# A change to a kernel

A Trainium2 kernel in raw Bass. Each change is traced through the code before it is run; then its result is given, and at the end why.

## The inputs

The reference program's inputs, by name, type and shape:

~~~text
x: float32 [16, 128, 128]
ctx_1024: float32 [16, 128, 128]
L0_attn_Wq: float32 [128, 128]
L0_attn_bq: float32 [128]
L0_attn_Wk: float32 [128, 128]
L0_attn_bk: float32 [128]
L0_attn_Wv: float32 [128, 128]
L0_attn_bv: float32 [128]
L0_attn_Wo: float32 [128, 128]
L0_attn_bo: float32 [128]
L0_xattn_Wq: float32 [128, 128]
L0_xattn_Wk: float32 [128, 128]
L0_xattn_Wv: float32 [128, 128]
L0_xattn_bv: float32 [128]
L0_xattn_Wo: float32 [128, 128]
L0_xattn_bo: float32 [128]
L0_ffn_router_w1: float32 [128, 128]
L0_ffn_router_w2: float32 [128, 16]
L0_ffn_w1: float32 [16, 128, 256]
L0_ffn_w2: float32 [16, 128, 256]
L0_ffn_w3: float32 [16, 256, 128]
~~~

## The kernel

This version passes the check below.

~~~python
import numpy as np
import concourse.bass as bass
from concourse import mybir
from contextlib import ExitStack
B, S, D = 16, 128, 128
H, HD = 16, 8
E, CAP, F = 16, 32, 256
HT = 4
NG = B // HT
MT = F // 128
EPS = 1e-5
MASKED = -1e30
RSQRT_MAGIC = 1597463007
NEWTON = 3
C_ID, C_HM, C_IOTA = 0, 128, 128 + H
C_END = C_IOTA + CAP
WQ, WK, WV, WO, XQ, XK, XV, XO, RW1 = range(9)
BV, BO, XBV, XBO = range(4)
def constants():
    c = np.zeros((128, C_END), np.float32)
    c[:, C_ID:C_ID + 128] = np.eye(128)
    p = np.arange(128)
    c[:, C_HM:C_HM + H] = (p[:, None] // HD == np.arange(H)) * np.float32(HD ** -0.5)
    c[:, C_IOTA:C_IOTA + CAP] = np.arange(CAP)
    own = np.zeros((128, HT), np.float32)
    own[p, (p // HD) % HT] = 1.0
    q, k = p[:, None], p[None, :]
    causal = np.where(k <= q, 0.0, MASKED)
    strict = np.where((k < q) | ((q == 0) & (k == 0)), 0.0, MASKED)
    return np.concatenate([c, own], 1), np.stack([np.eye(128), causal, strict], 1).astype(np.float32)
def decoder_kernel(nc, x, ctx_t, consts, masks, weights, bias_cols, bias_rows, rw2, w1, w2, w3, out):
    f32, bf16, i32 = mybir.dt.float32, mybir.dt.bfloat16, mybir.dt.int32
    ALU, ACT, AX = mybir.AluOpType, mybir.ActivationFunctionType, mybir.AxisListType
    ctx = ExitStack()
    with ctx:
        def sb(name, shape, dt=f32):
            return ctx.enter_context(nc.sbuf_tensor(name, shape, dt))
        def ps(name, shape):
            return ctx.enter_context(nc.psum_tensor(name, shape, f32))
        def sem(name):
            return ctx.enter_context(nc.semaphore(name))
        resid = sb("resid", [128, B, 128])
        kv = sb("kv", [128, 4 * B * 128])
        qt = kv[:, 0:2048].rearrange("p (b q) -> p b q", b=B)
        kt = kv[:, 2048:4096].rearrange("p (b k) -> p b k", b=B)
        vt = kv[:, 4096:6144].rearrange("p (b k) -> p b k", b=B)
        work = sb("work", [128, 8192])
        cst = sb("cst", [128, C_END + HT])
        maskf = sb("maskf", [128, 3, 128])
        ident = cst[:, C_ID:C_ID + 128]
        head_mask = cst[:, C_HM:C_HM + H]
        iota = cst[:, C_IOTA:C_IOTA + CAP]
        own = cst[:, C_END:C_END + HT]
        ident_b = sb("ident_b", [128, 128], bf16)
        mask_b = [sb(f"mask_b{i}", [128, HT, 128], bf16) for i in range(2)]
        wt = sb("wt", [128, 9, 128])
        wo_own = [sb(f"wo_own{i}", [128, HT, 128]) for i in range(2)]
        bcol = sb("bcol", [128, 2])
        brow = sb("brow", [128, 4, 128])
        rw2p = sb("rw2p", [128, 32])
        keys_bd = [work[:, 2048 * r:2048 * r + 2048].rearrange("p (h k) -> p h k", h=H) for r in range(2)]
        queries = [sb(f"queries{r}", [128, 128]) for r in range(2)]
        values = [sb(f"values{r}", [128, 128]) for r in range(2)]
        probs = [work[:, 4096 + 1024 * u:5120 + 1024 * u].rearrange("p (h k) -> p h k", h=8) for u in (0, 1)]
        probs_t = [work[:, 6144 + 512 * i:6656 + 512 * i] for i in range(4)]
        neg_max = [sb(f"neg_max{u}", [128, 8]) for u in range(2)]
        sums = [sb(f"sums{r}", [128, H]) for r in range(2)]
        rec_small = sb("rec_small", [128, H])
        rec = [sb(f"rec{r}", [128, HT, 4, 32]) for r in range(2)]
        rec_t = [sb(f"rec_t{r}", [128, HT, 128]) for r in range(2)]
        heads = [sb(f"heads{r}", [128, HT, 128]) for r in range(2)]
        bn6 = sb("bn6", [128, B, 6])
        mv = sb("mv", [128, B, 2])
        var = sb("var", [128, B])
        rs = sb("rs", [128, B])
        tmp = sb("tmp", [128, B])
        rsi = sb("rsi", [128, B], i32)
        normed4 = sb("normed4", [128, HT, 128])
        normed4_t = sb("normed4_t", [128, HT, 128])
        ctx4 = sb("ctx4", [128, HT, 128])
        hid = sb("hid", [128, HT, 128])
        hid_e = sb("hid_e", [128, HT, 128])
        lneg = sb("lneg", [128, 1])
        zsum = sb("zsum", [128, 1])
        probs_e = sb("probs_e", [128, 128])
        left = sb("left", [128, 128])
        top = sb("top", [128, CAP])
        tsum = sb("tsum", [128, 1])
        picked = sb("picked", [128, 128])
        place = sb("place", [128, 2, 128])
        ones = sb("ones", [128, 128])
        place_t = sb("place_t", [128, 2, 128])
        sel = [sb(f"sel{r}", [128, E, CAP]) for r in range(2)]
        selw = [sb(f"selw{r}", [128, E, CAP]) for r in range(2)]
        scatter = sb("scatter", [128, B, 4, 128])
        exp_in = kv[:, :].rearrange("p (e b c) -> p e b c", e=E, b=B)
        exp_out = work[:, :].rearrange("p (b m d) -> p b m d", b=B, m=4)
        exp_out_g = work[:, :].rearrange("p (g b m d) -> p g b m d", g=NG, b=HT, m=4)
        w1s = [sb(f"w1s{r}", [128, F]) for r in range(2)]
        w2s = [sb(f"w2s{r}", [128, F]) for r in range(2)]
        w3s = [sb(f"w3s{r}", [128, MT, 128]) for r in range(2)]
        gate_s = [sb(f"gate_s{m}", [128, 512]) for m in range(MT)]
        act_s = [sb(f"act_s{r}", [128, MT, 512]) for r in range(2)]
        y_s = [sb(f"y_s{r}", [128, NG, 128]) for r in range(2)]
        score_p = ps("score_p", [128, 4, HT, 128])
        turn_p = [ps(f"turn_p{i}", [128, HT, 128]) for i in range(2)]
        heads_p = ps("heads_p", [128, HT, 128])
        aux_p = ps("aux_p", [128, HT, 128])
        banks = [score_p[:, i] for i in range(4)] + [turn_p[0][:], turn_p[1][:], heads_p[:], aux_p[:]]
        s_x = sem("s_x")
        s_const = sem("s_const")
        s_ctx = sem("s_ctx")
        s_dve_const = sem("s_dve_const")
        s_pool_const = sem("s_pool_const")
        s_n4 = sem("s_n4")
        s_n4t = sem("s_n4t")
        s_n4c = sem("s_n4c")
        s_qp = sem("s_qp")
        s_kp = sem("s_kp")
        s_vp = sem("s_vp")
        s_qk_out = sem("s_qk_out")
        s_v_out = sem("s_v_out")
        s_biased = sem("s_biased")
        s_keys = sem("s_keys")
        s_q = sem("s_q")
        s_v = sem("s_v")
        s_scored = sem("s_scored")
        s_maxed = sem("s_maxed")
        s_exped = sem("s_exped")
        s_rec = sem("s_rec")
        s_rec_turned = sem("s_rec_turned")
        s_rec_copied = sem("s_rec_copied")
        s_turned = sem("s_turned")
        s_turn_copied = sem("s_turn_copied")
        s_mixed = sem("s_mixed")
        s_heads = sem("s_heads")
        s_projected = sem("s_projected")
        s_added = sem("s_added")
        s_r1 = sem("s_r1")
        s_r1e = sem("s_r1e")
        s_r1d = sem("s_r1d")
        s_r1s = sem("s_r1s")
        s_lg = sem("s_lg")
        s_lm = sem("s_lm")
        s_le = sem("s_le")
        s_place = sem("s_place")
        s_pt = sem("s_pt")
        s_pc = sem("s_pc")
        s_sel = sem("s_sel")
        s_selw = sem("s_selw")
        s_gat = sem("s_gat")
        s_gc = sem("s_gc")
        s_st = sem("s_st")
        s_sc = sem("s_sc")
        s_w = [sem(f"s_w{r}") for r in range(2)]
        s_gate = sem("s_gate")
        s_value = sem("s_value")
        s_silu = sem("s_silu")
        s_act = sem("s_act")
        s_y = sem("s_y")
        s_yc = sem("s_yc")
        s_yd = [sem(f"s_yd{r}") for r in range(2)]
        s_comb = sem("s_comb")
        s_fin = sem("s_fin")
        s_out = sem("s_out")
        CONSTS = 16 * 6
        block = ctx.enter_context(nc.Block())
        JOBS = 2 * B
        PREPS = JOBS // HT
        def at_least(n, least):
            return not isinstance(n, int) or n >= least
        def steps(engine, step, slot):
            step(0)
            with engine.Fori(1, 3) as k:
                step(k, SELF)
            step(3)
            step(4)
            with engine.Fori(5, 7) as k:
                step(k, CROSS)
            step(7)
            slot(JOBS, 0, k=PREPS)
            slot(JOBS + 1, 1, k=PREPS)
        SELF, CROSS = 0, 1
        def kind_of(n, kind):
            return kind if not isinstance(n, int) else SELF if n < B else CROSS
        @block.sync
        def _(sp):
            for g in range(NG):
                sp.dma_start(resid[:, HT * g:HT * g + HT, :],
                             x[HT * g:HT * g + HT].rearrange("b s d -> s b d")).then_inc(s_x, 16)
                if g == 0:
                    sp.dma_start(cst[:], consts).then_inc(s_const, 16)
                    sp.dma_start(wt[:], weights).then_inc(s_const, 16)
                    sp.dma_start(maskf[:], masks).then_inc(s_const, 16)
                    sp.dma_start(bcol[:], bias_cols).then_inc(s_const, 16)
                    sp.dma_start(brow[:], bias_rows).then_inc(s_const, 16)
            sp.wait_ge(s_pool_const, 1)
            sp.dma_start(rw2p[:, 0:E], rw2).then_inc(s_const, 16)
            sp.dma_start(ctx4[:], ctx_t[0]).then_inc(s_ctx, 16)
            with sp.Fori(1, NG) as g:
                sp.wait_ge(s_vp, g + NG)
                sp.dma_start(ctx4[:], ctx_t[g]).then_inc(s_ctx, 16)
            def load(e, r):
                sp.dma_start(w1s[r][:], w1[e]).then_inc(s_w[r], 16)
                sp.dma_start(w2s[r][:], w2[e]).then_inc(s_w[r], 16)
                sp.dma_start(w3s[r][:], w3[e].rearrange("(m p) d -> p m d", m=MT)).then_inc(s_w[r], 16)
            def spread(m, e4):
                e = m * 4 + e4
                sp.wait_ge(s_yc, e + 1)
                for b4 in range(HT):
                    dst = exp_out_g[CAP * e4:CAP * e4 + CAP, :, b4, m, :]
                    sp.dma_start(dst, y_s[e4 % 2][CAP * b4:CAP * b4 + CAP, :, :]).then_inc(s_yd[e4 % 2], 16)
            load(0, 0)
            load(1, 1)
            with sp.Fori(0, E // 4 - 1) as m:
                for e4 in range(4):
                    spread(m, e4)
                    load(m * 4 + e4 + 2, e4 % 2)
            for e4 in range(4):
                spread(E // 4 - 1, e4)
                if e4 < 2:
                    load(E - 2 + e4, e4 % 2)
            for g in range(NG):
                sp.wait_ge(s_fin, HT * (g + 1))
                sp.dma_start(out[HT * g:HT * g + HT].rearrange("b s d -> s b d"),
                             resid[:, HT * g:HT * g + HT, :]).then_inc(s_out, 16)
            sp.wait_ge(s_out, 16 * NG)
        @block.tensor
        def _(pe):
            pe.wait_ge(s_const, CONSTS)
            def piece(q, i, kind, bank):
                wq, wk, wv = (WQ, WK, WV) if kind == SELF else (XQ, XK, XV)
                source = normed4_t if kind == SELF else ctx4
                if i == 0:
                    pe.wait_ge(s_n4, q + 1)
                    for b in range(HT):
                        last = nc.tensor.transpose(bank[:, b, :], normed4[:, b, :], ident)
                    last.then_inc(s_n4t, 1)
                elif i == 1:
                    pe.wait_ge(s_n4c, q + 1)
                    nc.tensor.matmul(bank, wt[:, wq, :], normed4_t[:], start=True, stop=True).then_inc(s_qp, 1)
                elif i == 2:
                    if kind == CROSS:
                        pe.wait_ge(s_ctx, q * 16 - 16 * (NG - 1))
                    nc.tensor.matmul(bank, wt[:, wk, :], source[:], start=True, stop=True).then_inc(s_kp, 1)
                else:
                    for b in range(HT):
                        last = nc.tensor.matmul(bank[:, b, :], source[:, b, :], wt[:, wv, :], start=True, stop=True)
                    last.then_inc(s_vp, 1)
            for i in range(4):
                piece(0, i, SELF, banks[i])
            pe.wait_ge(s_dve_const, 1)
            def score(n, r, u, kind):
                if at_least(n, 1):
                    pe.wait_ge(s_exped, n * 2 + u - 1)
                elif u == 0:
                    pe.wait_ge(s_qk_out, 2)
                    pe.wait_ge(s_v_out, 1)
                if u == 0:
                    pe.wait_ge(s_keys, n + 1)
                    pe.wait_ge(s_q, n + 1)
                for i in (2 * u, 2 * u + 1):
                    nc.tensor.matmul(score_p[:, i], ident_b[:], mask_b[kind][:], start=True, stop=False)
                    last = nc.tensor.matmul(score_p[:, i], queries[r][:], keys_bd[r][:, HT * i:HT * i + HT, :],
                                            start=False, stop=True)
                last.then_inc(s_scored, 1)
            def turn(n, g):
                if g % 2 == 0:
                    pe.wait_ge(s_exped, n * 2 + g // 2 + 1)
                if at_least(n, 1) or g >= 2:
                    pe.wait_ge(s_turn_copied, n * 4 + g - 1)
                for j in range(HT):
                    last = nc.tensor.transpose(turn_p[g % 2][:, j, :], probs[g // 2][:, HT * (g % 2) + j, :], ident)
                last.then_inc(s_turned, 1)
            def mix(n, r, g):
                if g == 0:
                    pe.wait_ge(s_v, n + 1)
                    if at_least(n, 1):
                        pe.wait_ge(s_added, n)
                pe.wait_ge(s_turn_copied, n * 4 + g + 1)
                rows = slice(32 * g, 32 * g + 32)
                last = nc.tensor.matmul(heads_p[rows], values[r][:, rows], probs_t[g], start=True, stop=True)
                if g == 3:
                    last.then_inc(s_mixed, 1)
            def turn_rec(n, r, i, q):
                pe.wait_ge(s_rec, n + 1)
                if isinstance(n, int) and n >= HT * (PREPS - 1):
                    pe.wait_ge(s_rec_copied, n)
                    i = None
                if i == 0:
                    pe.wait_ge(s_n4c, q + 1)
                elif i == 3:
                    pe.wait_ge(s_v_out, q + 1)
                elif i is not None:
                    pe.wait_ge(s_qk_out, q * 2 + i)
                for j in range(HT):
                    last = nc.tensor.transpose(aux_p[:, j, :], rec[r][:, j].rearrange("p g w -> p (g w)"), ident)
                last.then_inc(s_rec_turned, 1)
            def project(n, r, kind):
                pe.wait_ge(s_heads, n + 1)
                for j in range(HT):
                    last = nc.tensor.matmul(heads_p[:, 0, :], heads[r][:, j, :], wo_own[kind][:, j, :],
                                            start=(j == 0), stop=(j == HT - 1))
                last.then_inc(s_projected, 1)
            def slot(n, b, kind=None, prep=None, k=None):
                r = b % 2
                has, has1, has2 = not isinstance(n, int) or n < JOBS, at_least(n, 1) and (not isinstance(n, int) or n <= JOBS), at_least(n, 2)
                if has:
                    score(n, r, 0, kind_of(n, kind))
                if has2:
                    project(n - 2, r, kind_of(n - 2 if isinstance(n, int) else n, kind))
                if has1:
                    turn(n - 1, 0)
                    turn(n - 1, 1)
                    mix(n - 1, 1 - r, 0)
                if has:
                    score(n, r, 1, kind_of(n, kind))
                if has1:
                    turn_rec(n - 1, 1 - r, (b - 1) % HT, k if b == 0 else k + 1)
                    mix(n - 1, 1 - r, 1)
                    turn(n - 1, 2)
                    turn(n - 1, 3)
                    mix(n - 1, 1 - r, 2)
                if prep is not None:
                    if has1:
                        pe.wait_ge(s_rec_copied, n)
                    piece(prep[0], b, prep[1], aux_p[:])
                if has1:
                    mix(n - 1, 1 - r, 3)
            def step(k, kind=None):
                for b in range(HT):
                    n = k * HT + b
                    prep = None if isinstance(k, int) and k == PREPS - 1 else (k + 1, kind_of((k + 1) * HT if isinstance(k, int) else k, kind))
                    slot(n, b, kind, prep, k)
            steps(pe, step, slot)
            pe.wait_ge(s_added, JOBS)
            with pe.Fori(0, NG) as g:
                pe.wait_ge(s_n4, g + PREPS + 1)
                for b in range(HT):
                    last = nc.tensor.transpose(banks[0][:, b, :], normed4[:, b, :], ident)
                last.then_inc(s_n4t, 1)
                pe.wait_ge(s_n4c, g + PREPS + 1)
                nc.tensor.matmul(banks[1], wt[:, RW1, :], normed4_t[:], start=True, stop=True).then_inc(s_r1, 1)
                pe.wait_ge(s_r1s, g + 1)
                for b in range(HT):
                    last = nc.tensor.matmul(banks[2][32 * b:32 * b + 32, 0, :], rw2p[:], hid[:, b, :], start=True, stop=True)
                last.then_inc(s_lg, 1)
                pe.wait_ge(s_place, g + 1)
                for i in range(2):
                    last = nc.tensor.transpose(banks[3][:, i, :], place[:, i, :], ident)
                last.then_inc(s_pt, 1)
                for b in range(HT):
                    pe.wait_ge(s_sel, g * HT + b + 1)
                    if b < 2:
                        pe.wait_ge(s_gc, g * HT)
                        pe.wait_ge(s_sc, g * HT)
                    else:
                        pe.wait_ge(s_gc, g * HT + b - 1)
                        pe.wait_ge(s_sc, g * HT + b - 1)
                    nc.tensor.matmul(banks[4 + b % 2], normed4[:, b, :], sel[b % 2][:], start=True, stop=True).then_inc(s_gat, 1)
                    pe.wait_ge(s_selw, g * HT + b + 1)
                    for m in range(4):
                        last = nc.tensor.transpose(banks[6 + b % 2][:, m, :], selw[b % 2][:, 4 * m:4 * m + 4, :], ident)
                    last.then_inc(s_st, 1)
            def gate_value(e, e4):
                r = e4 % 2
                pe.wait_ge(s_w[r], (e - e4) * 24 + 48 * (e4 // 2 + 1))
                for m in range(MT):
                    if not (isinstance(e, int) and e == 0):
                        pe.wait_ge(s_act, e * MT + m - 1)
                    cols = slice(128 * m, 128 * m + 128)
                    nc.tensor.matmul(banks[m], w1s[r][:, cols], exp_in[:, e], start=True, stop=True).then_inc(s_gate, 1)
                    nc.tensor.matmul(banks[2 + m], w2s[r][:, cols], exp_in[:, e], start=True, stop=True).then_inc(s_value, 1)
            def outputs(e, e4):
                r = e4 % 2
                pe.wait_ge(s_act, e * MT + MT)
                if not (isinstance(e, int) and e < 2):
                    pe.wait_ge(s_yc, e - 1)
                for g in range(NG):
                    for m in range(MT):
                        last = nc.tensor.matmul(banks[4 + r][:, g, :], act_s[r][:, m, 128 * g:128 * g + 128],
                                                w3s[r][:, m, :], start=(m == 0), stop=(m == MT - 1))
                last.then_inc(s_y, 1)
            pe.wait_ge(s_gc, B)
            gate_value(0, 0)
            for e4 in range(3):
                gate_value(e4 + 1, e4 + 1)
                outputs(e4, e4)
            with pe.Fori(1, E // 4) as m4:
                for e4 in range(4):
                    gate_value(m4 * 4 + e4, e4)
                    outputs(m4 * 4 + e4 - 1, (e4 + 3) % 4)
            outputs(E - 1, 3)
            for r in range(2):
                pe.wait_ge(s_yd[r], 16 * HT * E // 2)
            pe.wait_ge(s_sc, B)
            pe.wait_ge(s_act, E * MT)
            for b in range(B):
                if b >= 4:
                    pe.wait_ge(s_fin, b - 3)
                for m in range(4):
                    last = nc.tensor.matmul(banks[b % 4][:, 0, :], scatter[:, b, m, :], exp_out[:, b, m, :],
                                            start=(m == 0), stop=(m == 3))
                last.then_inc(s_comb, 1)
        @block.scalar
        def _(act):
            act.wait_ge(s_const, CONSTS)
            def piece(q, i, kind, bank):
                group = (q if kind == SELF else q - NG) * HT
                if i == 0:
                    act.wait_ge(s_n4t, q + 1)
                    if at_least(q, 1):
                        act.wait_ge(s_qp, q)
                        act.wait_ge(s_vp, q)
                    nc.scalar.copy(normed4_t[:], bank).then_inc(s_n4c, 1)
                elif i in (1, 2):
                    act.wait_ge((s_qp, s_kp)[i - 1], q + 1)
                    out = (qt, kt)[i - 1][:, bass.ds(group, HT), :]
                    if kind == SELF:
                        last = nc.scalar.activation(out, bank, ACT.Identity, bias=bcol[:, i - 1:i])
                    else:
                        last = nc.scalar.copy(out, bank)
                    last.then_inc(s_qk_out, 1)
            for i in range(3):
                piece(0, i, SELF, banks[i])
            def exps(n, r, u):
                act.wait_ge(s_maxed, n * 2 + u + 1)
                if at_least(n, 1):
                    act.wait_ge(s_turned, n * 4 + 2 * u - 2)
                if at_least(n, 2) and u == 0:
                    act.wait_ge(s_rec, n - 1)
                for h in range(8):
                    last = nc.scalar.activation(probs[u][:, h, :], score_p[:, 2 * u + h // HT, h % HT, :], ACT.Exp,
                                                bias=neg_max[u][:, h:h + 1], accum_out=sums[r][:, 8 * u + h:8 * u + h + 1])
                last.then_inc(s_exped, 1)
            def slot(n, b, kind=None, prep=None, k=None):
                if not isinstance(n, int) or n < JOBS:
                    exps(n, b % 2, 0)
                if at_least(n, 1) and (not isinstance(n, int) or n <= JOBS):
                    act.wait_ge(s_rec_turned, n)
                    if at_least(n, 3):
                        act.wait_ge(s_heads, n - 2)
                    nc.scalar.copy(rec_t[1 - b % 2][:], aux_p[:]).then_inc(s_rec_copied, 1)
                if not isinstance(n, int) or n < JOBS:
                    if prep is not None and b < 3:
                        piece(prep[0], b, prep[1], aux_p[:])
                    exps(n, b % 2, 1)
            def step(k, kind=None):
                for b in range(HT):
                    prep = None if isinstance(k, int) and k == PREPS - 1 else (k + 1, kind_of((k + 1) * HT if isinstance(k, int) else k, kind))
                    slot(k * HT + b, b, kind, prep, k)
            steps(act, step, slot)
            with act.Fori(0, NG) as g:
                act.wait_ge(s_n4t, g + PREPS + 1)
                nc.scalar.copy(normed4_t[:], banks[0]).then_inc(s_n4c, 1)
                act.wait_ge(s_r1, g + 1)
                nc.scalar.activation(hid_e[:], banks[1], ACT.Exp, scale=-1.0).then_inc(s_r1e, 1)
                act.wait_ge(s_lm, g + 1)
                nc.scalar.activation(probs_e[:], banks[2][:, 0, :], ACT.Exp, bias=lneg[:], accum_out=zsum[:]).then_inc(s_le, 1)
                act.wait_ge(s_pt, g + 1)
                nc.scalar.copy(place_t[:], banks[3][:, 0:2, :]).then_inc(s_pc, 1)
                for b in range(HT):
                    act.wait_ge(s_gat, g * HT + b + 1)
                    nc.scalar.copy(exp_in[:, :, g * HT + b, :],
                                   banks[4 + b % 2].rearrange("p a b -> p (a b)").rearrange("p (e c) -> p e c", e=E)
                                   ).then_inc(s_gc, 1)
            def silu(e):
                for m in range(MT):
                    act.wait_ge(s_gate, e * MT + m + 1)
                    if not (isinstance(e, int) and e == 0):
                        act.wait_ge(s_act, e * MT + m - 1)
                    nc.scalar.activation(gate_s[m][:], banks[m], ACT.Silu).then_inc(s_silu, 1)
            def copy_out(e, e4):
                act.wait_ge(s_y, e + 1)
                if not (isinstance(e, int) and e < 2):
                    act.wait_ge(s_yd[e4 % 2], (e - e4) * 8 * HT + 16 * HT * (e4 // 2))
                nc.scalar.copy(y_s[e4 % 2][:], banks[4 + e4 % 2]).then_inc(s_yc, 1)
            silu(0)
            for e4 in range(3):
                silu(e4 + 1)
                copy_out(e4, e4)
            with act.Fori(1, E // 4) as m4:
                for e4 in range(4):
                    silu(m4 * 4 + e4)
                    if e4 == 0:
                        act.wait_ge(s_y, m4 * 4)
                        act.wait_ge(s_yd[1], m4 * 32 * HT - 16 * HT)
                        nc.scalar.copy(y_s[1][:], banks[5]).then_inc(s_yc, 1)
                    else:
                        copy_out(m4 * 4 + e4 - 1, e4 - 1)
            copy_out(E - 1, 3)
        @block.gpsimd
        def _(pool):
            nc.gpsimd.memset(rw2p[:], 0.0).then_inc(s_pool_const, 1)
            nc.gpsimd.memset(ones[:], 1.0).then_inc(s_pool_const, 1)
            def add_bias(q, kind):
                pool.wait_ge(s_n4, q + 1)
                group = resid[:, bass.ds((q if kind == SELF else q - NG) * HT, HT), :]
                row = brow[:, BO if kind == SELF else XBO, :].unsqueeze(1).broadcast_to([128, HT, 128])
                nc.gpsimd.tensor_tensor(group, group, row, ALU.add).then_inc(s_biased, 1)
            def fetch(n, r, kind, q=None):
                batch = n if kind == SELF else n - B
                if q is not None:
                    pool.wait_ge(s_qk_out, q * 2 + 2)
                if at_least(n, 2):
                    pool.wait_ge(s_scored, n * 2 - 2)
                nc.gpsimd.tensor_tensor(keys_bd[r], kt[:, batch, :].unsqueeze(1).broadcast_to([128, H, 128]),
                                        head_mask.unsqueeze(2).broadcast_to([128, H, 128]), ALU.mult
                                        ).then_inc(s_keys, 1)
                nc.gpsimd.tensor_copy(queries[r][:], qt[:, batch, :]).then_inc(s_q, 1)
            def fetch_values(n, r, kind, q=None):
                if q is not None:
                    pool.wait_ge(s_v_out, q + 1)
                if at_least(n, 2):
                    pool.wait_ge(s_mixed, n - 1)
                nc.gpsimd.tensor_copy(values[r][:], vt[:, n if kind == SELF else n - B, :]).then_inc(s_v, 1)
            pool.wait_ge(s_const, CONSTS)
            fetch(0, 0, SELF, 0)
            add_bias(0, SELF)
            def step(k, kind=None):
                last_step = isinstance(k, int) and k == PREPS - 1
                for b in range(HT):
                    n = k * HT + b
                    fetch_values(n, b % 2, kind_of(n, kind), k if b == 0 else None)
                    if not (last_step and b == 3):
                        fetch(n + 1, (b + 1) % 2, kind_of(n + 1 if isinstance(n, int) else n, kind), k + 1 if b == 3 else None)
                    if b == 1 and not last_step:
                        add_bias(k + 1, kind_of((k + 1) * HT if isinstance(k, int) else k, kind))
            def no_slot(n, b, k):
                pass
            steps(pool, step, no_slot)
            with pool.Fori(0, NG) as g:
                for b in range(HT):
                    pool.wait_ge(s_sel, g * HT + b + 1)
                    if b >= 2:
                        pool.wait_ge(s_st, g * HT + b - 1)
                    else:
                        pool.wait_ge(s_st, g * HT)
                    nc.gpsimd.tensor_tensor(selw[b % 2][:], sel[b % 2][:],
                                            place_t[:, 1, 32 * b:32 * b + E].unsqueeze(2).broadcast_to([128, E, CAP]),
                                            ALU.mult).then_inc(s_selw, 1)
        @block.vector
        def _(dve):
            def stats(first, col):
                for i in range(HT):
                    nc.vector.bn_stats(bn6[:, col + i, :], resid[:, first + i, :])
                dve.drain()
                for i in range(HT):
                    nc.vector.bn_aggr(mv[:, col + i, :], bn6[:, col + i, :])
            def rsqrt(cols):
                v, y, w, i = var[:, cols], rs[:, cols], tmp[:, cols], rsi[:, cols]
                dve.drain()
                nc.vector.tensor_scalar(v, mv[:, cols, 1], EPS, None, ALU.add)
                dve.drain()
                nc.vector.tensor_scalar(i, v.bitcast(i32), 1, None, ALU.logical_shift_right)
                dve.drain()
                nc.vector.tensor_scalar(y.bitcast(i32), i, -1.0, float(RSQRT_MAGIC), ALU.mult, ALU.add)
                for _ in range(NEWTON):
                    dve.drain()
                    nc.vector.tensor_tensor(w, y, y, ALU.mult)
                    dve.drain()
                    nc.vector.scalar_tensor_tensor(w, w, -0.5, v, ALU.mult, ALU.mult)
                    dve.drain()
                    nc.vector.scalar_tensor_tensor(y, w, 1.5, y, ALU.add, ALU.mult)
                dve.drain()
            def normalise(first, col, count):
                if not (isinstance(count, int) and count == 0):
                    dve.wait_ge(s_n4t, count)
                for b in range(HT):
                    last = nc.vector.tensor_scalar(normed4[:, b, :], resid[:, first + b, :], mv[:, bass.ds(col + b, 1), 0],
                                                   rs[:, bass.ds(col + b, 1)], ALU.subtract, ALU.mult)
                last.then_inc(s_n4, 1)
            dve.wait_ge(s_const, CONSTS)
            nc.vector.tensor_copy(ident_b[:], maskf[:, 0, :])
            for i in range(2):
                nc.vector.tensor_copy(mask_b[i][:], maskf[:, 1 + i, :].unsqueeze(1).broadcast_to([128, HT, 128]))
            for i, w in enumerate((WO, XO)):
                last = nc.vector.tensor_tensor(wo_own[i][:], wt[:, w, :].unsqueeze(1).broadcast_to([128, HT, 128]),
                                               own.unsqueeze(2).broadcast_to([128, HT, 128]), ALU.mult)
            last.then_inc(s_dve_const, 1)
            for g in range(NG):
                dve.wait_ge(s_x, g * 16 + 16)
                stats(g * HT, g * HT)
            rsqrt(slice(0, B))
            normalise(0, 0, 0)
            def values_out(q, kind, bank):
                dve.wait_ge(s_vp, q + 1)
                group = (q if kind == SELF else q - NG) * HT
                row = brow[:, BV if kind == SELF else XBV, :].unsqueeze(1).broadcast_to([128, HT, 128])
                return nc.vector.tensor_tensor(vt[:, bass.ds(group, HT), :], bank, row, ALU.add).then_inc(s_v_out, 1)
            values_out(0, SELF, banks[3])
            def maximum(n, u):
                dve.wait_ge(s_scored, n * 2 + u + 1)
                nc.vector.tensor_reduce(neg_max[u][:], score_p[:, 2 * u:2 * u + 2].rearrange("p a h k -> p (a h) k"),
                                        AX.X, ALU.max, negate=True).then_inc(s_maxed, 1)
            def copy_turned(n, g):
                dve.wait_ge(s_turned, n * 4 + g + 1)
                nc.vector.tensor_copy(probs_t[g], turn_p[g % 2][:].rearrange("p a b -> p (a b)")).then_inc(s_turn_copied, 1)
            def slot(n, b, kind=None, prep=None, k=None):
                r = b % 2
                has, has1, has2 = not isinstance(n, int) or n < JOBS, at_least(n, 1) and (not isinstance(n, int) or n <= JOBS), at_least(n, 2)
                if has:
                    maximum(n, 0)
                if prep is not None and b == 0:
                    q, to = prep
                    if to == CROSS:
                        dve.drain()
                        stats((q - NG) * HT, 0)
                        rsqrt(slice(0, HT))
                        normalise((q - NG) * HT, 0, q)
                    else:
                        normalise(q * HT, q * HT, q)
                if has2:
                    dve.wait_ge(s_projected, n - 1)
                    batch = n - 2 if kind_of(n - 2 if isinstance(n, int) else n, kind) == SELF else n - 2 - B
                    if b == 2:
                        dve.wait_ge(s_biased, k + 1)
                    nc.vector.tensor_tensor(resid[:, batch, :], heads_p[:, 0, :], resid[:, batch, :], ALU.add).then_inc(s_added, 1)
                if has1:
                    copy_turned(n - 1, 0)
                    copy_turned(n - 1, 1)
                if has:
                    maximum(n, 1)
                if has1:
                    dve.wait_ge(s_exped, n * 2)
                    if at_least(n, 3):
                        dve.wait_ge(s_rec_turned, n - 2)
                    nc.vector.reciprocal(rec_small[:], sums[1 - r][:])
                    dve.drain()
                    nc.vector.tensor_copy(rec[1 - r][:], rec_small[:].rearrange("p (g j) -> p j g", j=HT).unsqueeze(3)
                                          .broadcast_to([128, HT, 4, 32])).then_inc(s_rec, 1)
                    copy_turned(n - 1, 2)
                    copy_turned(n - 1, 3)
                if prep is not None and b == 3:
                    values_out(prep[0], prep[1], aux_p[:])
                if has1:
                    dve.wait_ge(s_mixed, n)
                    dve.wait_ge(s_rec_copied, n)
                    nc.vector.tensor_tensor(heads[1 - r][:], heads_p[:], rec_t[1 - r][:], ALU.mult).then_inc(s_heads, 1)
            def step(k, kind=None):
                for b in range(HT):
                    prep = None if isinstance(k, int) and k == PREPS - 1 else (k + 1, kind_of((k + 1) * HT if isinstance(k, int) else k, kind))
                    slot(k * HT + b, b, kind, prep, k)
            steps(dve, step, slot)
            dve.wait_ge(s_added, JOBS)
            dve.wait_ge(s_pool_const, 2)
            with dve.Fori(0, NG) as g:
                dve.wait_ge(s_gat, g * HT)
                stats(g * HT, 0)
                rsqrt(slice(0, HT))
                normalise(g * HT, 0, g + PREPS)
                dve.wait_ge(s_r1e, g + 1)
                nc.vector.tensor_scalar(hid_e[:], hid_e[:], 1.0, None, ALU.add).then_inc(s_r1d, 1)
                dve.wait_ge(s_r1d, g * 2 + 1)
                nc.vector.reciprocal(hid_e[:], hid_e[:]).then_inc(s_r1d, 1)
                dve.wait_ge(s_r1d, g * 2 + 2)
                nc.vector.tensor_tensor(hid[:], hid_e[:], banks[1], ALU.mult).then_inc(s_r1s, 1)
                dve.wait_ge(s_lg, g + 1)
                nc.vector.tensor_reduce(lneg[:], banks[2][:, 0, :], AX.X, ALU.max, negate=True).then_inc(s_lm, 1)
                dve.wait_ge(s_le, g + 1)
                nc.vector.tensor_copy(left[:], probs_e[:])
                for i in range(CAP // 8):
                    dve.drain()
                    nc.vector.max(top[:, 8 * i:8 * i + 8], left[:])
                    dve.drain()
                    nc.vector.match_replace(left[:], top[:, 8 * i:8 * i + 8], left[:], -1.0)
                dve.drain()
                nc.vector.tensor_scalar(picked[:], left[:], 0.0, None, ALU.is_lt)
                nc.vector.reduce_sum(tsum[:], top[:], AX.X)
                dve.drain()
                nc.vector.tensor_tensor_scan(left[:], ones[:], picked[:], 0.0, ALU.mult, ALU.add)
                nc.vector.scalar_tensor_tensor(tsum[:], zsum[:], 1e-9, tsum[:], ALU.mult, ALU.add)
                dve.drain()
                nc.vector.tensor_tensor(place[:, 0, :], left[:], picked[:], ALU.mult)
                nc.vector.reciprocal(tsum[:], tsum[:])
                dve.drain()
                nc.vector.tensor_scalar(place[:, 0, :], place[:, 0, :], -1.0, None, ALU.add)
                nc.vector.scalar_tensor_tensor(place[:, 1, :], probs_e[:], tsum[:, 0:1], picked[:], ALU.mult, ALU.mult).then_inc(s_place, 1)
                dve.wait_ge(s_pc, g + 1)
                def select(b):
                    if b >= 2:
                        dve.wait_ge(s_selw, g * HT + b - 1)
                        dve.wait_ge(s_gat, g * HT + b - 1)
                    else:
                        dve.wait_ge(s_selw, g * HT)
                        dve.wait_ge(s_gat, g * HT)
                    nc.vector.tensor_tensor(sel[b % 2][:], place_t[:, 0, 32 * b:32 * b + E].unsqueeze(2).broadcast_to([128, E, CAP]),
                                            iota.unsqueeze(1).broadcast_to([128, E, CAP]), ALU.is_equal).then_inc(s_sel, 1)
                def copy_scatter(b):
                    dve.wait_ge(s_st, g * HT + b + 1)
                    nc.vector.tensor_copy(scatter[:, g * HT + b, :, :], banks[6 + b % 2]).then_inc(s_sc, 1)
                select(0)
                select(1)
                copy_scatter(0)
                select(2)
                copy_scatter(1)
                select(3)
                copy_scatter(2)
                copy_scatter(3)
            def activate(e, r):
                for m in range(MT):
                    dve.wait_ge(s_silu, e * MT + m + 1)
                    dve.wait_ge(s_value, e * MT + m + 1)
                    if not (isinstance(e, int) and e < 2):
                        dve.wait_ge(s_y, e - 1)
                    nc.vector.tensor_tensor(act_s[r][:, m, :], gate_s[m][:], banks[2 + m].rearrange("p a b -> p (a b)"),
                                            ALU.mult).then_inc(s_act, 1)
            activate(0, 0)
            activate(1, 1)
            with dve.Fori(1, E // 2) as e2:
                for r in range(2):
                    activate(e2 * 2 + r, r)
            for b in range(B):
                dve.wait_ge(s_comb, b + 1)
                nc.vector.tensor_tensor(resid[:, b, :], banks[b % 4][:, 0, :], resid[:, b, :], ALU.add).then_inc(s_fin, 1)
def kernel(x, ctx_1024, L0_attn_Wq, L0_attn_bq, L0_attn_Wk, L0_attn_bk, L0_attn_Wv, L0_attn_bv, L0_attn_Wo, L0_attn_bo,
           L0_xattn_Wq, L0_xattn_Wk, L0_xattn_Wv, L0_xattn_bv, L0_xattn_Wo, L0_xattn_bo,
           L0_ffn_router_w1, L0_ffn_router_w2, L0_ffn_w1, L0_ffn_w2, L0_ffn_w3):
    import concourse.bacc as bacc
    from concourse.bass_utils import run_bass_kernel_spmd
    consts, masks = constants()
    square = [L0_attn_Wq, L0_attn_Wk, L0_attn_Wv, L0_attn_Wo, L0_xattn_Wq, L0_xattn_Wk, L0_xattn_Wv, L0_xattn_Wo]
    weights = np.stack([np.asarray(w).T for w in square] + [np.asarray(L0_ffn_router_w1)], 1)
    rows = np.stack([np.asarray(r) for r in (L0_attn_bv, L0_attn_bo, L0_xattn_bv, L0_xattn_bo)])
    arrays = {
        "x": np.asarray(x),
        "ctx_t": np.asarray(ctx_1024).reshape(NG, HT * S, D).transpose(0, 2, 1),
        "consts": consts,
        "masks": masks,
        "weights": weights,
        "bias_cols": np.stack([np.asarray(L0_attn_bq), np.asarray(L0_attn_bk)], 1),
        "bias_rows": np.broadcast_to(rows, (128, 4, 128)),
        "rw2": np.asarray(L0_ffn_router_w2),
        "w1": np.asarray(L0_ffn_w1),
        "w2": np.asarray(L0_ffn_w2),
        "w3": np.asarray(L0_ffn_w3),
    }
    arrays = {k: np.ascontiguousarray(v) for k, v in arrays.items()}
    nc = bacc.Bacc("TRN2", target_bir_lowering=False, num_devices=1)
    aps = {k: nc.dram_tensor(k, v.shape, mybir.dt.from_np(v.dtype), kind="ExternalInput").ap() for k, v in arrays.items()}
    out = nc.dram_tensor("out", (B, S, D), mybir.dt.float32, kind="ExternalOutput").ap()
    decoder_kernel(nc, **aps, out=out)
    return run_bass_kernel_spmd(nc, [arrays], core_ids=[0]).results[0]["out"]
~~~

## The check

Each version is built for the chip and then run in the instruction-level simulator with its race detector on. The run must end, and the outputs must be finite and agree with the reference within bounds. A version can fail by a data race, a semaphore race, a deadlock, NaN or inf, wrong values, a read of memory that it has not written, or a refusal by the build. The simulator fills memory that was never written with NaN and refuses most reads of bytes that still belong to an earlier tile.

## Change 1, to the kernel above

~~~diff
--- before.py
+++ after.py
@@ -181,6 +181,7 @@
             slot(JOBS, 0, k=PREPS)
             slot(JOBS + 1, 1, k=PREPS)
         SELF, CROSS = 0, 1
+        PIECES = {SELF: (0, 1, 2, 3), CROSS: (2, 0, 1, 3)}
         def kind_of(n, kind):
             return kind if not isinstance(n, int) else SELF if n < B else CROSS
         @block.sync
@@ -282,7 +283,7 @@
                 last = nc.tensor.matmul(heads_p[rows], values[r][:, rows], probs_t[g], start=True, stop=True)
                 if g == 3:
                     last.then_inc(s_mixed, 1)
-            def turn_rec(n, r, i, q):
+            def turn_rec(n, r, i, q, nth=None):
                 pe.wait_ge(s_rec, n + 1)
                 if isinstance(n, int) and n >= HT * (PREPS - 1):
                     pe.wait_ge(s_rec_copied, n)
@@ -292,7 +293,7 @@
                 elif i == 3:
                     pe.wait_ge(s_v_out, q + 1)
                 elif i is not None:
-                    pe.wait_ge(s_qk_out, q * 2 + i)
+                    pe.wait_ge(s_qk_out, q * 2 + nth)
                 for j in range(HT):
                     last = nc.tensor.transpose(aux_p[:, j, :], rec[r][:, j].rearrange("p g w -> p (g w)"), ident)
                 last.then_inc(s_rec_turned, 1)
@@ -313,18 +314,22 @@
                     turn(n - 1, 0)
                     turn(n - 1, 1)
                     mix(n - 1, 1 - r, 0)
+                    if b == 0 or prep is None:
+                        turn_rec(n - 1, 1 - r, 3, k)
+                    else:
+                        done = PIECES[prep[1]][:b]
+                        turn_rec(n - 1, 1 - r, done[-1], k + 1, sum(i in (1, 2) for i in done))
+                    mix(n - 1, 1 - r, 1)
                 if has:
                     score(n, r, 1, kind_of(n, kind))
                 if has1:
-                    turn_rec(n - 1, 1 - r, (b - 1) % HT, k if b == 0 else k + 1)
-                    mix(n - 1, 1 - r, 1)
                     turn(n - 1, 2)
                     turn(n - 1, 3)
                     mix(n - 1, 1 - r, 2)
                 if prep is not None:
                     if has1:
                         pe.wait_ge(s_rec_copied, n)
-                    piece(prep[0], b, prep[1], aux_p[:])
+                    piece(prep[0], PIECES[prep[1]][b], prep[1], aux_p[:])
                 if has1:
                     mix(n - 1, 1 - r, 3)
             def step(k, kind=None):
@@ -442,9 +447,9 @@
                         act.wait_ge(s_heads, n - 2)
                     nc.scalar.copy(rec_t[1 - b % 2][:], aux_p[:]).then_inc(s_rec_copied, 1)
                 if not isinstance(n, int) or n < JOBS:
+                    exps(n, b % 2, 1)
                     if prep is not None and b < 3:
-                        piece(prep[0], b, prep[1], aux_p[:])
-                    exps(n, b % 2, 1)
+                        piece(prep[0], PIECES[prep[1]][b], prep[1], aux_p[:])
             def step(k, kind=None):
                 for b in range(HT):
                     prep = None if isinstance(k, int) and k == PREPS - 1 else (k + 1, kind_of((k + 1) * HT if isinstance(k, int) else k, kind))
@@ -524,7 +529,7 @@
                     fetch_values(n, b % 2, kind_of(n, kind), k if b == 0 else None)
                     if not (last_step and b == 3):
                         fetch(n + 1, (b + 1) % 2, kind_of(n + 1 if isinstance(n, int) else n, kind), k + 1 if b == 3 else None)
-                    if b == 1 and not last_step:
+                    if b == 2 and not last_step:
                         add_bias(k + 1, kind_of((k + 1) * HT if isinstance(k, int) else k, kind))
             def no_slot(n, b, k):
                 pass
@@ -601,20 +606,19 @@
                 has, has1, has2 = not isinstance(n, int) or n < JOBS, at_least(n, 1) and (not isinstance(n, int) or n <= JOBS), at_least(n, 2)
                 if has:
                     maximum(n, 0)
-                if prep is not None and b == 0:
-                    q, to = prep
-                    if to == CROSS:
-                        dve.drain()
-                        stats((q - NG) * HT, 0)
-                        rsqrt(slice(0, HT))
-                        normalise((q - NG) * HT, 0, q)
-                    else:
-                        normalise(q * HT, q * HT, q)
+                if has1:
+                    dve.wait_ge(s_exped, n * 2)
+                    nc.vector.reciprocal(rec_small[:], sums[1 - r][:])
+                    dve.drain()
+                    if at_least(n, 3):
+                        dve.wait_ge(s_rec_turned, n - 2)
+                    nc.vector.tensor_copy(rec[1 - r][:], rec_small[:].rearrange("p (g j) -> p j g", j=HT).unsqueeze(3)
+                                          .broadcast_to([128, HT, 4, 32])).then_inc(s_rec, 1)
                 if has2:
-                    dve.wait_ge(s_projected, n - 1)
                     batch = n - 2 if kind_of(n - 2 if isinstance(n, int) else n, kind) == SELF else n - 2 - B
                     if b == 2:
                         dve.wait_ge(s_biased, k + 1)
+                    dve.wait_ge(s_projected, n - 1)
                     nc.vector.tensor_tensor(resid[:, batch, :], heads_p[:, 0, :], resid[:, batch, :], ALU.add).then_inc(s_added, 1)
                 if has1:
                     copy_turned(n - 1, 0)
@@ -622,21 +626,21 @@
                 if has:
                     maximum(n, 1)
                 if has1:
-                    dve.wait_ge(s_exped, n * 2)
-                    if at_least(n, 3):
-                        dve.wait_ge(s_rec_turned, n - 2)
-                    nc.vector.reciprocal(rec_small[:], sums[1 - r][:])
-                    dve.drain()
-                    nc.vector.tensor_copy(rec[1 - r][:], rec_small[:].rearrange("p (g j) -> p j g", j=HT).unsqueeze(3)
-                                          .broadcast_to([128, HT, 4, 32])).then_inc(s_rec, 1)
                     copy_turned(n - 1, 2)
                     copy_turned(n - 1, 3)
+                if prep is not None and b == 0 and prep[1] == SELF:
+                    normalise(prep[0] * HT, prep[0] * HT, prep[0])
                 if prep is not None and b == 3:
                     values_out(prep[0], prep[1], aux_p[:])
                 if has1:
+                    dve.wait_ge(s_rec_copied, n)
                     dve.wait_ge(s_mixed, n)
-                    dve.wait_ge(s_rec_copied, n)
                     nc.vector.tensor_tensor(heads[1 - r][:], heads_p[:], rec_t[1 - r][:], ALU.mult).then_inc(s_heads, 1)
+                if prep is not None and b == 0 and prep[1] == CROSS:
+                    dve.drain()
+                    stats((prep[0] - NG) * HT, 0)
+                    rsqrt(slice(0, HT))
+                    normalise((prep[0] - NG) * HT, 0, prep[0])
             def step(k, kind=None):
                 for b in range(HT):
                     prep = None if isinstance(k, int) and k == PREPS - 1 else (k + 1, kind_of((k + 1) * HT if isinstance(k, int) else k, kind))
~~~

### Trace

1. The hunks in order.
 - `PIECES` is a new table: SELF keeps 0,1,2,3 and CROSS becomes 2,0,1,3.
 - `turn_rec` gains `nth`, used in the `s_qk_out` wait that guards aux_p.
 - PE `slot`: `turn_rec` and `mix(.,1)` move ahead of `score(n, r, 1)`, and the piece index comes from `PIECES`. This touches aux_p, heads_p and probs_t.
 - ACT `slot`: the piece moves behind `exps(n, ., 1)`.
 - Pool: `add_bias` moves from b==1 to b==2 (resid, s_n4, s_biased).
 - DVE `slot`: the reciprocal and `rec` copy move to just after `maximum(n,0)`, the SELF normalise goes after `copy_turned(.,3)`, the CROSS stats and normalise go after the heads multiply, and two pairs of waits swap order.

2. Names and shapes. `PIECES` stands in the enclosing scope before the engine blocks. `prep[1]` is always a kind: in Fori `kind_of` returns `kind`, and integer steps compare with B. At b=1..3 `PIECES[...][:b]` is non-empty. ACT runs pieces for b<3 only, and both orders hold index 3 last, so ACT never meets 3 and DVE's `values_out` at b==3 still matches. No new buffer or operand is added.

3. Does `nth` count correctly? SELF: b=1 done (0,) gives an s_n4c wait; b=2 done (0,1), nth 1, waits `q*2+1`; b=3 nth 2. CROSS: b=1 done (2,), nth 1, waits 2q+1; b=2 done (2,0), last is 0, waits `s_n4c, q + 1`; b=3 done (2,0,1), last is 1, nth 2, waits 2q+2. For q=4 these are 9, s_n4c 5 and 10. ACT alone increments s_qk_out, once for the key copy and once for the query copy, in queue order (the Trainium skill's PSUM page says ScalarE's queue is strict FIFO). The values fit.

4. aux_p in full. Slot n on PE: turn_rec(n-1), then the piece behind `s_rec_copied, n`. The next writer is turn_rec(n) in slot n+1, which waits for the reader of that piece (step 3). At b=0 the call passes 3 and k, so it waits `s_v_out, k+1`, produced by `values_out(k)` at the end of the previous step. Step 7: slot 28 passes arg 27, which is below 28, and waits s_v_out 8; there are exactly 8 values_out (q=0..7). Slots 29 to 32 pass args 28 to 31 and wait s_rec_copied 28..31, the previous copies. Slot 33 has `has1` false. In slot 0 nothing has used aux_p before. No bank overlap is left.

5. Can the earlier DVE rec block form a cycle? In slot n DVE waits `s_exped, n*2`, that is exps(n-1,1). ACT slot n-1 needs s_rec_turned n-1 (PE turn_rec(n-2) in slot n-1), s_heads n-3, s_maxed 2n and s_turned 4(n-1), all from slot n-1 or earlier. n=1: exps(0,1) needs s_maxed 2, posted in DVE slot 0. n=13: s_exped 26, needing s_turned 48 from turn(11,3), in PE slot 12. No cycle.
 PE turn_rec(n-1) waits s_rec n, now posted after `maximum(n,0)`, whose score(n,0) is earlier on PE. mix(n-1,1) needs turn_copied 4n-2, from copy_turned(n-1,1), before `maximum(n,1)` on DVE. Since score(n,1) now follows those, DVE must not need it earlier; it does not.

6. Does the ACT reordering stall? The ACT piece waits for the PE piece of slot n, which waits rec_copied n, posted earlier on ACT. exps(n,1) needs s_turned 4n, from turn(n-1,3), and that comes before the PE piece. turn(n-1,3) needs s_turn_copied 4n-2, already posted. exps(n+1,0) comes after the piece, and PE needs s_exped 2n+1 only in slot n+1 (turn(n,0)). Score(n+1,0) needs only exps(n,0). Closed.

7. SELF normalise. PE piece 0 at b=0 waits s_n4 q+1 and holds up mix(n-1,3). DVE posts s_n4 after copy_turned(n-1,3) and before waiting s_mixed n. copy_turned(n-1,3) needs turn(n-1,3), before the piece. n=4: s_n4 3 is posted ahead of s_mixed 4. Slot 0: maximum(0,1), then normalise; PE has issued score(0,1). Closed.

8. CROSS normalise after heads. At slot 12 the PE piece is 2, needing only s_ctx 16, so mix(11,3) runs and DVE gets s_mixed 12. DVE then posts s_n4 5, and PE piece 0 in slot 13 takes it. Piece 1 in slot 14 waits s_n4c 5, from ACT in slot 13. The first ctx4 load has no wait; load g=1 waits s_vp 5, posted by q=4's piece 3 in slot 15, and q=5 first reads at slot 16 after s_ctx 32. q=7 needs s_ctx 64, load g=3 after s_vp 7, slot 23. Good.

9. Reused data. normed4_t at CROSS piece 0 is guarded by s_qp q and s_vp q; for q=4 the SELF piece 3 of q=3 was the last reader, s_vp 4. normed4 is guarded by `dve.wait_ge(s_n4t, count)`. kt group 0 is now overwritten at slot 12, while its self keys were fetched for jobs 0..3; those fetches precede s_keys, scores and exps that ACT has waited through. At k=6 group 3 (batches 12..15) was fetched by job 15. mv/rs columns 0..3 are rewritten only for q≥4, after drains. At k=6 the stats of batches 12..15 need self adds up to slot 17; the current slot is 24.

10. Pool `add_bias(k+1)` at b=2 waits s_n4 k+2, posted in DVE slot b=0, so the CROSS stats and reads are finished. DVE needs s_biased k+1 at b==2, which is add_bias(k) of the previous step (k=0: the one before the loop). fetch(n+1) precedes it on Pool, so job 4k+3 is not starved. At b=3 fetch waits s_qk_out 2(k+1)+2; ACT posts both by b=2 in either order. Closed.

11. rec, sums and rec_t. The reciprocal reads sums[1-r] after s_exped 2n; exps(n+1,0) overwrites that buffer only after s_rec n. A `drain` stands between reciprocal and the copy from rec_small, which matters because the Trainium skill's VectorE page says consecutive ops do not secure a read after write. `rec[1-r]` was last read by turn_rec(n-3), covered by s_rec_turned n-2 ahead of the copy. rec_t keeps its s_heads n-2 wait.

12. heads_p. mix(n-1,0) waits s_added n-1 and project(n-2) waits s_heads n-1. The DVE add waits s_projected n-1 and the heads multiply waits s_mixed n. Moving mix 1 ahead stays behind mix 0 on PE, so the s_added guard covers it. The swapped waits are both kept. Slot 32: s_exped 64, s_rec_turned 30, s_projected 31, all reached; slot 33 adds job 31.

13. Weighing. No cycle, unordered access or changed arithmetic turned up. The riskiest access is turn_rec's earlier overwrite of aux_p after a CROSS key piece, closed by `pe.wait_ge(s_qk_out, q * 2 + nth)`. The tightest cycle candidate is the late normalise, closed by the CROSS order starting with piece 2. The forecast is a pass.

Verdict before the run: it passes the check (chance of passing: 93 in 100).

### Result

The version passed the check.

## Why change 1 passed

A near version deadlocked:

~~~text
DeadlockException: Deadlock detected!
simulate(): machine quiescent with 14 timeline(s) still parked — deadlock:
  Core 0: PE waits for DVE, DVE waits for PE.
  The program has branches, so an instruction said to be still to come may never run.
  Core 0: PE is stuck at I-573 (Matmult, kernel.py:238): s_n4 (Sem105) is 2 and must be >= 3. DVE I-3952 (TensorScalarPtr, kernel.py:575) would add 1, but comes 13 instructions after I-3891, where DVE is stuck; 4 more instructions would add to it.
[cut]
~~~

From that version to this one:

~~~diff
--- before.py
+++ after.py
@@ -629,4 +629,6 @@
                     copy_turned(n - 1, 2)
                     copy_turned(n - 1, 3)
+                if prep is not None and b == 0 and prep[1] == SELF:
+                    normalise(prep[0] * HT, prep[0] * HT, prep[0])
                 if prep is not None and b == 3:
                     values_out(prep[0], prep[1], aux_p[:])
@@ -635,13 +637,9 @@
                     dve.wait_ge(s_mixed, n)
                     nc.vector.tensor_tensor(heads[1 - r][:], heads_p[:], rec_t[1 - r][:], ALU.mult).then_inc(s_heads, 1)
-                if prep is not None and b == 0:
-                    q, to = prep
-                    if to == CROSS:
-                        dve.drain()
-                        stats((q - NG) * HT, 0)
-                        rsqrt(slice(0, HT))
-                        normalise((q - NG) * HT, 0, q)
-                    else:
-                        normalise(q * HT, q * HT, q)
+                if prep is not None and b == 0 and prep[1] == CROSS:
+                    dve.drain()
+                    stats((prep[0] - NG) * HT, 0)
+                    rsqrt(slice(0, HT))
+                    normalise((prep[0] - NG) * HT, 0, prep[0])
             def step(k, kind=None):
                 for b in range(HT):
~~~

The tightest spot is slot `b == 0`. PE issues `piece(...)` before `mix(n - 1, 1 - r, 3)`, and only that mix raises `s_mixed`. In the SELF order piece 0 comes first and waits on `s_n4`. DVE must therefore normalise before it waits on `s_mixed`, and the added SELF branch stands ahead of `dve.wait_ge(s_mixed, n)`. It stands behind `copy_turned(n - 1, 3)`, whose transposes PE issues before the piece, and its own wait, `s_n4t` q, is met by piece 0 of the group before.

The near version normalised both kinds after the heads multiply. Its message shows PE needing `s_n4` 3 and holding 2. That is q = 2 in slot 4: q = 1 got through in slot 0, where `has1` is false and nothing is mixed. DVE was parked earlier in its own stream, likely on `s_mixed` 4, which the blocked PE could not post.

CROSS may stay late because `PIECES` starts with 2. In slot 12 that piece needs only `s_ctx` 16, so mix 3 runs, DVE passes `s_mixed` 12, and `s_n4` 5 arrives for piece 0 in slot 13. The new order for aux_p is held by `q * 2 + nth`.

The deciding rule comes from the code: a wait ahead of an increment on one in-order queue must not depend on that increment. The message confirms the cycle between PE and DVE.

The trace in hindsight. The forecast was right. Steps 7 and 8 decided it: step 7 put `s_n4` 3 ahead of `s_mixed` 4 in slot 4, and step 8 showed that piece 2 lets CROSS normalise after the heads multiply. Recounted, the waits for q = 4 (9, 5, 10), the `s_rec_copied` values 28 to 31 and the `s_ctx` values 16, 32 and 64 all agree with the code. The pass settles, for the simulator, the doubts about cycles, aux_p reuse and the moved `add_bias`. No step rested on left-out lines. Nothing was run on a chip.

To carry over. When a producer block is moved later on one engine, check each wait now ahead of it against the other engine's program order: the increment waited for must not stand behind the consumer of the moved block. Do this for each kind of step whose order differs.
